# A change to a kernel

A Trainium2 kernel in raw Bass. Each change is traced through the code before it is run; then its result is given, and at the end why.

## The inputs

From the reference program:

~~~python
kernel_name = 'mk_vit_tower_cls_d1_tok_img768_r4_720362'
~~~

The reference program's inputs, by name, type and shape:

~~~text
x: float32 [16, 3, 96, 96]
cls_tok: float32 [1, 1, 192]
L0_tok_W_emb: float32 [768, 192]
L0_tok_b_emb: float32 [192]
L0_tok_pos_embedding: float32 [1, 37, 192]
L0_tok_cls_token: float32 [1, 1, 192]
L0_attn_qkv_w: float32 [576, 192]
L0_attn_out_w: float32 [192, 192]
L0_attn_anchor_q: float32 [1, 12, 192]
L0_attn_w_local: float32 []
L0_attn_w_stride: float32 []
L0_attn_w_global: float32 []
L0_ffn_Wg: float32 [192, 8]
L0_ffn_W1: float32 [8, 192, 768]
L0_ffn_b1: float32 [8, 768]
L0_ffn_W2: float32 [8, 768, 192]
L0_ffn_b2: float32 [8, 192]
~~~

## The kernel

This version passes the check below. Parts that the changes do not touch are left out, as marked.

~~~python
from contextlib import ExitStack
import numpy as np
import concourse.bass as bass
from concourse import mybir
F32 = mybir.dt.float32
F32R = mybir.dt.float32r
I32 = mybir.dt.int32
U32 = mybir.dt.uint32
ALU = mybir.AluOpType
ACT = mybir.ActivationFunctionType
AX = mybir.AxisListType
IMAGES = 16
CH, SIDE, PATCH = 3, 96, 16
GRID = SIDE // PATCH
D = 192
SEQ = GRID * GRID + 2
TOK = IMAGES * SEQ
PER = 3
GTOK = PER * SEQ
GROUPS = -(-IMAGES // PER)
HALF = D // 2
HEADS, HD = 12, 16
HH = HEADS // 2
ANCH = 12
HA = HH * ANCH
TW = 2 * HD
PAIRS = HALF // TW
WIN, STRIDE = 12, 3
KS = 4
KCH = CH * PATCH * PATCH // 128
E, DF = 8, 768
FCH = DF // 128
TOP = 2
SLOTS = 128
REGION = -(-TOK // SLOTS)
EXTRA = (TOP * TOK - 1) // SLOTS
TILES = E + EXTRA
EMPTY = E * REGION
ROW = D + 2
PASS = DF // 2
AHEAD = 4
WARM = 30
HEAD = 128
TAIL = D - HEAD
DIRECT = GROUPS - 3
REPEATS = ((0, 1, 2), (3, 4, 5), (6, 7))
# ... lines 47 to 52 stand in the diff
def group(g):
    n = min(PER, IMAGES - PER * g)
    return g * GTOK, n * SEQ, n
CONSTS = {
    "ident": (128, 128),
    "band": (GTOK + 1, GTOK),
    "blk": (HALF, HALF),
    "ablk": (HA, HALF),
    "vmask": (GTOK, 2 * PER),
    "strided": (GTOK, GTOK),
    "tri": (GTOK, E * E),
    "order": (GTOK, E),
    "before": (GTOK, GTOK),
    "region": (1, E),
    "number": (128, GROUPS + 1),
    "repeat": (SEQ, GTOK),
    "expert": (1, E),
    "full": (1, E * (REGION - 1)),
    "tile": (1, EXTRA * E),
}
OFF = {}
_at = 0
for _n, (_p, _c) in CONSTS.items():
    OFF[_n] = _at
    _at += _c
CONST_COLS = _at
def constants():
    c = np.zeros((128, CONST_COLS), np.float32)
    def put(name, a):
        p, n = CONSTS[name]
        c[:p, OFF[name]:OFF[name] + n] = a.reshape(p, n)
    put("ident", np.eye(128))
    j, s = np.arange(GTOK)[:, None], np.arange(GTOK)[None, :]
    same = j // SEQ == s // SEQ
    band = same & (j >= s - WIN // 2) & (j < s + WIN - WIN // 2)
    pos = np.arange(GTOK) % SEQ
# ... lines 89 to 101 left out
    put("region", e * REGION * SLOTS)
# ... lines 103 to 105 left out
    put("expert", e)
    put("full", e[:, None] * REGION * SLOTS + np.arange(1, REGION)[None, :] * SLOTS)
    put("tile", np.broadcast_to(np.arange(EXTRA)[:, None], (EXTRA, E)))
    return c
def build(nc, x, cls_tok, w_emb, b_emb, pos_emb, cls0, qkv_w, out_w, anchor_q, w_loc, w_str, w_glo,
          wg, w1, b1, w2, b2, consts, out):
    sent = nc.dram_tensor("sent", (EMPTY + 1, SLOTS, ROW), F32).ap()
    sums = nc.dram_tensor("sums", (TOK + SLOTS, D), F32).ap()
    halves = nc.dram_tensor("halves", (2, E, DF), F32).ap()
    with ExitStack() as ctx:
# ... lines 116 to 119 left out
        def sem(name):
            return ctx.enter_context(nc.semaphore(name))
        ps = [ctx.enter_context(nc.psum_tensor(f"ps{i}", [128, 512], F32)) for i in range(8)]
# ... lines 123 to 133 left out
        blank = sb("blank", [SLOTS, ROW])
# ... lines 135 to 137 left out
        own = sb("own", [1, E], I32)
# ... lines 139 to 146 left out
        both = sb("both", [GTOK, GROUPS, E])
# ... lines 148 to 157 left out
        pool(w2_ahead)("w2_ahead", [128, AHEAD, FCH, D])
# ... lines 159 to 205 left out
        w2s = sb("w2s", [128, E, FCH, D])
        w1hi = sb("w1hi", [128, E, 2, DF], F32R)
# ... lines 208 to 211 left out
        tiles = sb("tiles", [1, 4, E])
        ge = sb("ge", [1, 2, EXTRA, E])
        tabf = sb("tabf", [1, 2, EXTRA])
        tab = sb("tab", [1, 2, EXTRA], I32)
        xs = sb("xs", [SLOTS, NS, ROW + TAIL])
        xhi = sb("xhi", [128, 2, 2, SLOTS], F32R)
        xlo = sb("xlo", [128, 2, SLOTS], F32R)
        xend = sb("xend", [END, 2, SLOTS], F32R)
        hid = sb("hid", [SLOTS, DF])
        hidT = sb("hidT", [128, FCH, SLOTS])
        ys = sb("ys", [SLOTS, 2, D])
        def const(name):
            p, n = CONSTS[name]
            return cst[:p, OFF[name]:OFF[name] + n]
        ident = const("ident")
        blk = const("blk")
        ablk = const("ablk")
        band = const("band")
        vmask = const("vmask")
        tri = const("tri")
        strided = const("strided")
        before = const("before")
        ident_in = sem("ident_in")
        consts_in = sem("consts_in")
        x_in = [sem(f"x_in{c}") for c in range(CH)]
        wemb_in = sem("wemb_in")
        qkvw_in = sem("qkvw_in")
        outw_in = sem("outw_in")
        pos_in = sem("pos_in")
        anc_in = sem("anc_in")
        wv_in = sem("wv_in")
        wg_in = sem("wg_in")
        w1_in = sem("w1_in")
        b1_in = sem("b1_in")
        bias_out = sem("bias_out")
# ... lines 247 to 252 stand in the diff
        added = sem("added")
        xs_in = [sem(f"xs_in{i}") for i in range(NS)]
        out_done = sem("out_done")
        pe_patch_turned = sem("pe_patch_turned")
        pe_base = sem("pe_base")
        pe_weights_turned = sem("pe_weights_turned")
        pe_embedded = sem("pe_embedded")
        pe_xhat_turned = sem("pe_xhat_turned")
        pe_qk = sem("pe_qk")
        pe_v = sem("pe_v")
        pe_key_sums = sem("pe_key_sums")
        pe_keys_turned = sem("pe_keys_turned")
        pe_queries_turned = sem("pe_queries_turned")
        pe_on_anchors = sem("pe_on_anchors")
        pe_keys_values = sem("pe_keys_values")
        pe_scores = sem("pe_scores")
        pe_from_anchors = sem("pe_from_anchors")
        pe_heads = sem("pe_heads")
        pe_projected = sem("pe_projected")
        pe_x2_turned = sem("pe_x2_turned")
        pe_logits = sem("pe_logits")
        pe_places = sem("pe_places")
        pe_counts = sem("pe_counts")
        pe_combine_turned = sem("pe_combine_turned")
        pe_out_bias = sem("pe_out_bias")
        pe_tile_turned = sem("pe_tile_turned")
        pe_hidden = sem("pe_hidden")
        pe_hidden_turned = sem("pe_hidden_turned")
        pe_answers = sem("pe_answers")
        dv = sem("dv")
        dv_qx_zero = sem("dv_qx_zero")
        dv_eps = sem("dv_eps")
        dv_posb_zero = sem("dv_posb_zero")
        dv_class_zero = sem("dv_class_zero")
        dv_one = sem("dv_one")
# ... lines 288 to 301 left out
        dv_windows = sem("dv_windows")
        dv_h2 = sem("dv_h2")
        dv_x2 = sem("dv_x2")
        dv_top = sem("dv_top")
        dv_logits = sem("dv_logits")
        dv_places = sem("dv_places")
        dv_both = sem("dv_both")
        dv_row = sem("dv_row")
        dv_combine = sem("dv_combine")
        dv_count = sem("dv_count")
        dv_tab = sem("dv_tab")
        dv_first = sem("dv_first")
        dv_w1_low = sem("dv_w1_low")
        dv_x_low = sem("dv_x_low")
        dv_hidden = sem("dv_hidden")
        dv_hidden_turned = sem("dv_hidden_turned")
        ac_patch_rows = sem("ac_patch_rows")
        ac_patches = sem("ac_patches")
        ac_band_exp = sem("ac_band_exp")
        ac_anchor_exp = sem("ac_anchor_exp")
        ac_base = sem("ac_base")
        ac_root = sem("ac_root")
        ac_weights = sem("ac_weights")
        ac_anchor_sum = sem("ac_anchor_sum")
        ac_xhat_turned = sem("ac_xhat_turned")
        ac_exp = sem("ac_exp")
        ac_v = sem("ac_v")
        ac_keys_turned = sem("ac_keys_turned")
        ac_local_queries = sem("ac_local_queries")
        ac_strided_queries = sem("ac_strided_queries")
        ac_global_queries = sem("ac_global_queries")
        ac_from_anchors = sem("ac_from_anchors")
        ac_heads = sem("ac_heads")
        ac_x2_turned = sem("ac_x2_turned")
        ac_weight_exp = sem("ac_weight_exp")
# ... lines 337 to 342 stand in the diff
        gp = sem("gp")
        gp_anchors = sem("gp_anchors")
        gp_ktok_one = sem("gp_ktok_one")
        gp_blank = sem("gp_blank")
        gp_own = sem("gp_own")
        gp_route_zero = sem("gp_route_zero")
        gp_bias_split = sem("gp_bias_split")
        gp_vexp_zero = sem("gp_vexp_zero")
        gp_blocks_zero = sem("gp_blocks_zero")
        gp_masked_values = sem("gp_masked_values")
        gp_head_values = sem("gp_head_values")
        gp_row = sem("gp_row")
        block = ctx.enter_context(nc.Block())
        def patches_of(wh, k):
            return xT[:, k, :].rearrange("p (b s) -> p b s", s=SEQ)[:, :, 2:SEQ].rearrange(
                "p b (i w) -> p w i b", w=GRID)[:, 3 * wh:3 * wh + 3]
        def patch_rows(c, wh):
            return xr[:, 3 * wh:3 * wh + 3, c * PATCH:(c + 1) * PATCH, :]
        def image_rows(c, wh):
            return ximg[:, c, :, 3 * PATCH * wh:3 * PATCH * (wh + 1)].rearrange("p y (w x) -> p w y x", x=PATCH)
        def load_rows(engine, c, i):
            engine.dma_start(ximg[i * IMAGES:(i + 1) * IMAGES, c].rearrange("p y w -> p (y w)"),
                             x.rearrange("b c (i y) w -> c i b (y w)", y=PATCH)[c, i]).then_inc(x_in[c], 16)
        def turned(u):
            return ps[u % 4][:, 0:3 * ROWS].rearrange("p (w i b) -> p w i b", w=3, b=IMAGES)
        def own_columns(g, kind, imgs):
            return qx[:, g % 2, kind].rearrange("p i (b x) -> p i b x", x=GTOK + SEQ)[:, :, 0:imgs, 0:SEQ]
        def xhat_bank(g):
            return ps[7] if g >= 4 else ps[g % 2]
        def by_image(bank, n, imgs):
            return bank.rearrange("p (i t) -> p i t", i=2)[:, :, 0:n].rearrange("p i (b s) -> p i b s", s=SEQ)
        w1lo = w1s[:].bitcast(F32R)
        def patches_over(engine):
            engine.wait_ge(pe_patch_turned, 2 * KCH)
        def turning_over(engine):
            engine.wait_ge(pe_weights_turned, 6)
            engine.wait_ge(pe_base, 1)
        def embedding_over(engine):
            engine.wait_ge(pe_embedded, GROUPS)
        def attention_over(engine):
            engine.wait_ge(pe_heads, GROUPS)
        @block.sync
        def _(sp):
            for c in range(CH):
                if c == CH - 1:
                    sp.dma_start(wemb[:], w_emb.rearrange("(k p) c -> p k c", p=128)).then_inc(wemb_in, 16)
                for i in range(GRID):
                    if i % 3 < 2:
                        load_rows(sp, c, i)
            sp.dma_start(cst[:, 128:], consts[:, 128:]).then_inc(consts_in, 16)
            sp.wait_ge(dv_posb_zero, 1)
            sp.dma_start(posa[0:1, :], cls_tok.rearrange("a b d -> (a b) d")).then_inc(pos_in, 16)
            sp.dma_start(posa[1:SEQ, :], pos_emb[0]).then_inc(pos_in, 16)
            sp.dma_start(posb[1:2, :], cls0.rearrange("a b d -> (a b) d")).then_inc(pos_in, 16)
            sp.dma_start(posb[2:SEQ, :], b_emb.partition_broadcast(SEQ - 2)).then_inc(pos_in, 16)
            sp.dma_start(qkvw[:], qkv_w.rearrange("(r p) c -> p r c", p=HALF)).then_inc(qkvw_in, 16)
            sp.dma_start(outw[:], out_w.rearrange("(r p) c -> p r c", p=HALF)).then_inc(outw_in, 16)
            sp.dma_start(wgs[:], wg.rearrange("(i p) e -> p i e", p=HALF)).then_inc(wg_in, 16)
            sp.dma_start(b2s[:], b2).then_inc(wg_in, 16)
            sp.wait_ge(x_in[CH - 1], 16 * GRID)
            sp.wait_ge(wemb_in, 16)
            sp.dma_start(b1s[:], b1).then_inc(b1_in, 16)
            sp.dma_start(w1s[TAIL:END, :, 1, :], b1.partition_broadcast(END - TAIL)).then_inc(b1_in, 16)
            for e in range(0, E, 2):
                sp.dma_start(w1s[:, e:e + 2, 0], w1[e:e + 2, 0:HEAD].rearrange("e p f -> p e f")).then_inc(w1_in, 16)
                sp.dma_start(w1s[0:TAIL, e:e + 2, 1], w1[e:e + 2, HEAD:D].rearrange("e p f -> p e f")).then_inc(w1_in, 16)
            sp.wait_ge(gp_blank, 1)
            sp.dma_start(sent.rearrange("r p c -> p r c"),
# ... lines 411 to 417 stand in the diff
            sp.wait_ge(b1_in, 32)
            sp.dma_start(halves[0], b1hi[:].bitcast(F32)).then_inc(bias_out, 16)
            sp.dma_start(halves[1], b1lo[:].bitcast(F32)).then_inc(bias_out, 16)
            sp.wait_ge(bias_out, 32)
# ... lines 422 to 429 stand in the diff
                sp.dma_start(w1hi[TAIL:128, e, 1, :].bitcast(F32), w1hi[0:TAIL, e, 1, :].bitcast(F32)).then_inc(dup_in[batch], 16)
            for e in REPEATS[0]:
                repeat_high(e)
            sp.wait_ge(sent_in, 16 * TOP * GROUPS)
            def load_tile(j):
                if j < E:
                    source = sent[j * REGION]
                else:
                    place_of = sp.value_load(tab[0:1, 1, j - E:j - E + 1], min_val=0, max_val=EMPTY)
                    source = sent[bass.ds(place_of, 1)].rearrange("r p c -> (r p) c")
                sp.dma_start(xs[:, j % NS, 0:D], source[:, 0:D]).then_inc(xs_in[j % NS], 16)
                sp.dma_start(xs[:, j % NS, D:], source[:, HEAD:]).then_inc(xs_in[j % NS], 16)
            for j in range(NS):
                load_tile(j)
            for e in REPEATS[1]:
                repeat_high(e)
            for g in range(GROUPS):
# ... lines 447 to 452 stand in the diff
            for j in range(NS, TILES):
                sp.wait_ge(pe_tile_turned, j - NS + 1)
                sp.wait_ge(added, 16 * (j - NS + 1))
                load_tile(j)
            sp.wait_ge(added, 16 * TILES)
            flat = out.rearrange("b s d -> (b s) d")
            sp.dma_start(flat.rearrange("(q r) c -> q (r c)", q=IMAGES),
                         sums[0:TOK].rearrange("(q r) c -> q (r c)", q=IMAGES)).then_inc(out_done, 16)
            sp.wait_ge(out_done, 16)
        @block.tensor
        def _(pe):
            def hold_clock(bank, count):
                for _ in range(count):
                    pe.matmul(bank[:, 0:128], ones[:], ones[:], start=True, stop=True)
            def hold_clock_aside(bank, count):
                for _ in range(count):
                    pe.matmul(bank[96:128, 0:128], ones[:, 0:32], ones[:], start=True, stop=True)
            pe.wait_ge(dv_one, 1)
            hold_clock(ps[4], WARM)
            pe.wait_ge(ident_in, 16)
            def turn_patches(k):
                for wh in range(2):
                    u = 2 * k + wh
                    if wh:
                        pe.wait_ge(ac_patch_rows, k // 2 + 1)
                    else:
                        pe.wait_ge(dv_patch_rows, k // 2 + 1)
                    if u >= 4:
                        pe.wait_ge(ac_patches if wh else dv_patches, k - 1)
                    for w in range(3):
                        last = pe.transpose(ps[u % 4][:, w * ROWS:(w + 1) * ROWS],
                                            xr[:, 3 * wh + w, 8 * k:8 * k + 8, :].rearrange("p y x -> p (y x)"),
                                            ident[0:ROWS, 0:ROWS])
                    last.then_inc(pe_patch_turned, 1)
            def embed_part(g, k):
# ... lines 488 to 500 left out
            for k in range(KCH):
                turn_patches(k)
                if k == 1:
                    hold_clock(ps[4], 10)
                if k >= 2:
                    first_parts(k - 2)
                if k == 3:
                    hold_clock(ps[4], 4)
# ... lines 509 to 511 left out
            for k, part in enumerate((posa, posb)):
# ... lines 513 to 545 left out
            def xhat_turn(g):
# ... lines 547 to 551 left out
                elif g >= 2:
# ... lines 553 to 558 left out
            hold_clock(ps[1], 2)
            xhat_turn(0)
            hold_clock(ps[1], 2)
            def project_qkv(g):
# ... lines 563 to 569 left out
                elif g == 1:
# ... lines 571 to 716 left out
                pe.matmul(ps[4][0:n, 0:E], before[0:n, 0:n], both[0:n, g, :], start=True, stop=False)
                pe.matmul(ps[4][0:n, 0:E], ones[:, 0:n], run[:, g, :], start=False, stop=True).then_inc(pe_places, 1)
            def turn_combine(gs):
                pe.wait_ge(dv_combine, gs[-1] + 1)
                if gs[0] == 0:
                    pe.wait_ge(dv_keys_values, 2 * GROUPS)
                else:
                    pe.wait_ge(ac_combine_turned, 1)
                for g in gs:
                    n = group(g)[1]
                    last = pe.transpose(ps[5][0:E, (g - gs[0]) * GTOK:(g - gs[0]) * GTOK + n], comb[0:n, g, :], ident[0:n, 0:n])
                last.then_inc(pe_combine_turned, 1)
            def output_biases(gs):
                pe.wait_ge(ac_combine_turned, 1 if gs[0] == 0 else 2)
                if gs[0] == 0:
                    pe.wait_ge(dv_windows, 4 * GROUPS)
                    pe.wait_ge(ac_heads, GROUPS)
                else:
                    pe.wait_ge(dv_places, GROUPS)
                for g in gs:
                    t0, n, _ = group(g)
                    pe.matmul(ps[(6, 7, 4)[g // 2]][0:n, (g % 2) * 256:(g % 2) * 256 + D], cT[:, t0:t0 + n], b2s[:],
                              start=True, stop=True).then_inc(pe_out_bias, 1)
            for t in range(GROUPS + 5):
                if t == 3:
                    pe.wait_ge(wg_in, 32)
                if 0 <= t - 3 < GROUPS:
                    through_anchors(t - 3)
                for m in range(4):
                    if t == 3 and m == 2:
                        hold_clock_aside(ps[5], 10)
                    if t == GROUPS + 2:
                        if m == 0:
                            pe.wait_ge(ac_keys_turned, GROUPS)
                        hold_clock(ps[3], 3)
# ... lines 752 to 759 stand in the diff
                    if m == 0 and 0 <= t - 1 < GROUPS:
                        key_sums(t - 1)
                        turn_keys(t - 1)
                    if m == 0 and 1 <= t < 4:
                        xhat_turn(t + 1)
                    if m == 1 and 0 <= t - 2 < GROUPS:
                        turn_queries(t - 2)
                    if m == 1 and t == 3:
                        xhat_turn(5)
                    if m == 0 and t == GROUPS + 3:
                        hold_clock(ps[3], 3)
                    if m < 2 and 0 <= t - 4 < GROUPS:
                        outputs(t - 4, m)
                    if m == 0 and t == GROUPS + 3:
                        hold_clock(ps[3], 1)
# ... lines 775 to 799 stand in the diff
                    embed(t + 3)
                if t < GROUPS:
                    project_qkv(t)
                if t == 0:
                    turn_anchors()
# ... lines 805 to 819 stand in the diff
                    pe.wait_ge(dv_x_low, j - 1)
                pe.transpose(ps[j % 2][:, 0:SLOTS], xs[:, j % NS, 0:HEAD], ident)
                pe.transpose(ps[j % 2][:, SLOTS:2 * SLOTS],
                             xs[:, j % NS, HEAD:D + TAIL],
# ... lines 824 to 845 stand in the diff
                    pe.wait_ge(dv_hidden_turned, j)
                for c in range(2):
                    pe.wait_ge(dv_hidden if c else ac_hidden, j + 1)
                    for k in range(3):
                        last = pe.transpose(ps[4 + c][:, k * 128:(k + 1) * 128],
                                            hid[:, (3 * c + k) * 128:(3 * c + k + 1) * 128], ident)
                    last.then_inc(pe_hidden_turned, 1)
            def answers(j, expert):
                if j >= 2:
                    pe.wait_ge(ac_answers, j - 1)
                pe.wait_ge(ac_hidden_turned, j + 1)
                pe.wait_ge(dv_hidden_turned, j + 1)
                for k in range(FCH):
                    last = pe.matmul(ps[6 + j % 2][:, 0:D], hidT[:, k, :],
# ... lines 860 to 871 stand in the diff
                    pe.wait_ge(dv_w1_low, j + 1)
# ... lines 873 to 887 stand in the diff
                    turn_tokens(j + 2)
                if j == 0:
                    pe.wait_ge(dv_first, GROUPS)
                if j < TILES:
                    turn_hidden(j)
        @block.vector
        def _(ve):
            links = [0]
            def link(ins):
                links[0] += 1
                ins.then_inc(dv, 1)
                ve.wait_ge(dv, links[0])
            ve.memset(ones[:], 1.0).then_inc(dv_one, 1)
            ve.memset(posb[0:1, :], 0.0).then_inc(dv_posb_zero, 1)
            ve.memset(xT[:].rearrange("p k (b s) -> p k b s", s=SEQ)[:, :, :, 0:2], 0.0).then_inc(dv_class_zero, 1)
            ve.memset(epsv[:], EPS_LN).then_inc(dv_eps, 1)
            ve.memset(minus[:], -1.0)
            ve.memset(xhT[HALF:HALF + 1, 0, :], 1.0)
            ve.memset(wT[HALF:HALF + 1, 0, 0:2 * D], 1.0).then_inc(dv_plus_one, 1)
            ve.memset(qx[:], 0.0).then_inc(dv_qx_zero, 1)
            ve.wait_ge(dv_class_zero, 1)
            def anchor_features():
                ve.wait_ge(anc_in, 32)
                ve.tensor_scalar(anc[1][:], anc[0][:], 0.0, None, ALU.min).then_inc(dv_anchors, 1)
                ve.wait_ge(ac_anchor_exp, 1)
                ve.scalar_tensor_tensor(anc[3][:], anc[0][:], 0.0, anc[2][:], ALU.max, ALU.add).then_inc(dv_anchors, 1)
            for c in range(CH):
                ve.wait_ge(x_in[c], 16 * GRID)
                ve.tensor_copy(patch_rows(c, 0), image_rows(c, 0)).then_inc(dv_patch_rows, 1)
                for k in (2 * c, 2 * c + 1):
                    ve.wait_ge(pe_patch_turned, 2 * k + 1)
                    ve.tensor_copy(patches_of(0, k), turned(2 * k)).then_inc(dv_patches, 1)
                if c == 1:
                    anchor_features()
            def blend_from_largest():
# ... lines 923 to 1000 left out
            def own_blocks(g, i):
# ... lines 1002 to 1007 left out
                for r in range(PAIRS):
                    c = slice(TW * r, TW * (r + 1))
# ... lines 1010 to 1157 left out
            attention_over(ve)
            link(ve.tensor_scalar(xend[TAIL:BIAS_LO], ones[TAIL:BIAS_LO, 0:2].unsqueeze(2).broadcast_to([BIAS_LO - TAIL, 2, SLOTS]),
                                  0.0, None, ALU.mult))
            for r in (TAIL, BIAS_LO):
                link(ve.tensor_copy(xend[r:r + 1], ones[r:r + 1, 0:2].unsqueeze(2).broadcast_to([1, 2, SLOTS])))
            def weights_low(e):
                ve.wait_ge(ac_w1_high, e + 1)
                ve.tensor_tensor(w1lo[:, e, 0], w1s[:, e, 0], w1hi[:, e, 0].bitcast(F32), ALU.subtract)
                ve.tensor_tensor(w1lo[0:TAIL, e, 1], w1s[0:TAIL, e, 1], w1hi[0:TAIL, e, 1].bitcast(F32),
                                 ALU.subtract).then_inc(dv_w1_low, 1)
            ve.wait_ge(pe_counts, 1)
            ve.tensor_copy(counts[:], ps[0][0:1, 0:E]).then_inc(dv_count, 1)
            ve.wait_ge(dv_count, 1)
            weights_low(0)
            weights_low(1)
            count, start, end, rest = (tiles[:, k, :] for k in range(4))
            link(ve.tensor_tensor(full[:], counts[:].unsqueeze(2).broadcast_to([1, E, REGION - 1]),
                                  const("full").rearrange("p (e r) -> p e r", e=E), ALU.is_gt))
            link(ve.tensor_reduce(count, full[:], AX.X, ALU.add))
            link(ve.tensor_tensor(ge[:, 0, 0:E, :], count.unsqueeze(1).broadcast_to([1, E, E]),
                                  tri[0:1].rearrange("p (a b) -> p a b", a=E), ALU.mult))
            link(ve.tensor_reduce(start, ge[:, 0, 0:E, :], AX.X, ALU.add))
            link(ve.tensor_tensor(end, start, count, ALU.add))
            link(ve.tensor_scalar(rest, count, -1.0, float(REGION), ALU.mult, ALU.add))
            number = const("tile").rearrange("p (j e) -> p j e", e=E)
            link(ve.tensor_tensor(ge[:, 0], number, end.unsqueeze(1).broadcast_to([1, EXTRA, E]), ALU.is_ge))
            link(ve.tensor_tensor(ge[:, 1], ge[:, 0], rest.unsqueeze(1).broadcast_to([1, EXTRA, E]), ALU.mult))
            link(ve.tensor_reduce(tabf[:], ge[:], AX.X, ALU.add))
            link(ve.tensor_tensor(tabf[:, 1, :], tabf[:, 1, :], number[:, :, 0], ALU.add))
            link(ve.tensor_scalar(tabf[:, 0, :], tabf[:, 0, :], float(E - 1), None, ALU.min))
            link(ve.tensor_scalar(tabf[:, 1, :], tabf[:, 1, :], 1.0, float(EMPTY), ALU.add, ALU.min))
            ve.tensor_copy(tab[:], tabf[:]).then_inc(dv_tab, 1)
            def tokens_low(j):
                ve.wait_ge(ac_x_high, j + 1)
                if j >= 2:
                    ve.wait_ge(pe_hidden, 2 * (j - 1))
# ... lines 1194 to 1206 stand in the diff
                    ve.wait_ge(pe_hidden_turned, 2 * j)
                ve.tensor_scalar(hid[:, PASS:DF], ps[3][:, 0:PASS], 0.0, None, ALU.max).then_inc(dv_hidden, 1)
                if j + 2 < TILES:
                    tokens_low(j + 2)
                ve.wait_ge(pe_hidden_turned, 2 * j + 2)
                if j >= 1:
                    ve.wait_ge(pe_answers, j)
                ve.tensor_copy(hidT[:, 3:6, :].rearrange("p k t -> p (k t)"), ps[5][:, 0:PASS]).then_inc(dv_hidden_turned, 1)
                if j + 2 < E:
                    weights_low(j + 2)
        @block.scalar
        def _(ac):
            ac.dma_start(cst[:, 0:128], consts[:, 0:128]).then_inc(ident_in, 16)
            for c in range(CH):
                for i in range(GRID):
                    if i % 3 == 2:
                        load_rows(ac, c, i)
            ac.wait_ge(dv_one, 1)
            ac.activation(lead[:], ones[0:1, 0:1], ACT.Exp)
            ac.wait_ge(dv_class_zero, 1)
            for c in range(CH):
                ac.wait_ge(x_in[c], 16 * GRID)
                ac.activation(patch_rows(c, 1), image_rows(c, 1), ACT.Copy).then_inc(ac_patch_rows, 1)
                for k in (2 * c, 2 * c + 1):
                    ac.wait_ge(pe_patch_turned, 2 * k + 2)
                    ac.activation(patches_of(1, k), turned(2 * k + 1), ACT.Copy).then_inc(ac_patches, 1)
                if c == 1:
                    ac.wait_ge(dv_anchors, 1)
                    ac.activation(anc[2][:], anc[1][:], ACT.Exp).then_inc(ac_anchor_exp, 1)
                    ac.activation(lead[:], ones[0:1, 0:1], ACT.Sqrt)
            ac.wait_ge(pe_base, 1)
            ac.activation(hbase[:], ps[5][0:GTOK, 0:D], ACT.Copy).then_inc(ac_base, 1)
            ac.wait_ge(dv_eps, 1)
            def root(g, layer):
                t0, n, _ = group(g)
                ac.wait_ge(dv_moments, GROUPS * layer + g + 1)
                ac.activation(rstd[0:n, g:g + 1], mv[0:n, g, 1:2], ACT.Sqrt, bias=epsv[0:n, :]).then_inc(ac_root, 1)
            def xhat_out(g):
                t0, n, _ = group(g)
                ac.wait_ge(pe_xhat_turned, g + 1)
                ac.activation(xhT[0:HALF, :, t0:t0 + n],
                              xhat_bank(g)[0:HALF, 0:2 * GTOK].rearrange("p (i t) -> p i t", i=2)[:, :, 0:n],
                              ACT.Copy).then_inc(ac_xhat_turned, 1)
            def weights_out(m):
                i, r3 = m // 2, m % 2
                ac.wait_ge(pe_weights_turned, m + 1)
                ac.activation(wT[0:HALF, i, 288 * r3:288 * (r3 + 1)], ps[2 + m][0:HALF, 0:288], ACT.Copy).then_inc(ac_weights, 1)
# ... lines 1254 to 1262 left out
            def anchors_out():
                ac.wait_ge(pe_weights_turned, 5)
                ac.activation(woT[:].rearrange("p i c -> p (i c)"), ps[4][0:HALF, 0:2 * D], ACT.Copy).then_inc(ac_weights, 1)
                ac.wait_ge(pe_weights_turned, 6)
                ac.activation(aqs[:], ps[5][0:GTOK, 160:160 + D], ACT.Copy).then_inc(ac_anchor_sum, 1)
                ac.activation(aq[:].rearrange("p i c -> p (i c)"), ps[5][0:HALF, 0:2 * HA], ACT.Copy).then_inc(ac_weights, 1)
            def heads_out(g):
# ... lines 1270 to 1273 left out
                ac.activation(oT[:, g % 2, :, 0:n],
                              ps[7][0:HALF, 0:2 * GTOK].rearrange("p (i t) -> p i t", i=2)[:, :, 0:n], ACT.Copy).then_inc(ac_heads, 1)
            def spread(g):
# ... lines 1277 to 1281 left out
                for hh in range(HH):
                    ins = ac.activation(qlb[:, g % 2, :, hh, 0:n], turned_q, ACT.Copy, scale=blk[:, hh * HD:hh * HD + 1])
# ... lines 1284 to 1286 left out
                ac.activation(own_columns(g, 0, imgs), by_image(ps[2][0:HALF, 2 * GTOK:4 * GTOK], n, imgs), ACT.Copy).then_inc(ac_strided_queries, 1)
# ... lines 1288 to 1290 left out
                ac.activation(qgT[:, g % 2, :, 0:n],
                              ps[1][0:HALF, 0:2 * GTOK].rearrange("p (i t) -> p i t", i=2)[:, :, 0:n], ACT.Copy).then_inc(ac_global_queries, 1)
# ... lines 1293 to 1297 left out
            def x2_out(g):
# ... lines 1299 to 1302 left out
                ac.activation(x2T[:, g % 2, :, 0:n],
                              ps[1][0:HALF, 0:2 * GTOK].rearrange("p (i t) -> p i t", i=2)[:, :, 0:n],
                              ACT.Copy).then_inc(ac_x2_turned, 1)
            ac.wait_ge(dv_qx_zero, 1)
            patches_over(ac)
            def combine_out(c):
                lo, hi = 4 * c * GTOK, (4 * GTOK, TOK)[c]
                ac.wait_ge(pe_combine_turned, c + 1)
                ac.activation(cT[:, lo:hi], ps[5][0:E, 0:hi - lo], ACT.Copy).then_inc(ac_combine_turned, 1)
            def weights_high(e):
                ac.activation(w1hi[:, e, 0], w1s[:, e, 0], ACT.Copy)
                ac.activation(w1hi[0:TAIL, e, 1], w1s[0:TAIL, e, 1], ACT.Copy).then_inc(ac_w1_high, 1)
            for t in range(GROUPS + 5):
                if 0 <= t - 1 < GROUPS:
# ... lines 1317 to 1320 left out
                    ac.activation(kT[:, (t - 1) % 3, :, 0:n],
                                  ps[3][0:HALF, 0:2 * GTOK].rearrange("p (i t) -> p i t", i=2)[:, :, 0:n], ACT.Copy).then_inc(ac_keys_turned, 1)
# ... lines 1323 to 1333 left out
                if t == GROUPS + 3:
# ... lines 1335 to 1337 left out
                    weight(GROUPS - 2)
                    root(GROUPS - 1, 1)
                    combine_out(0)
                    x2_out(GROUPS - 1)
                    weight(GROUPS - 1)
                if 0 <= t - 5 < GROUPS - 2:
                    x2_out(t - 5)
                if 0 <= t - 3 < GROUPS:
                    g = t - 3
                    t0, n, imgs = group(g)
                    ac.wait_ge(pe_from_anchors, g + 1)
                    if g >= 2:
                        ac.wait_ge(pe_heads, g - 1)
                    ac.activation(own_columns(g, 1, imgs), by_image(ps[0][0:HALF, 0:2 * GTOK], n, imgs), ACT.Copy).then_inc(ac_from_anchors, 1)
                if 0 <= t - 6 < GROUPS - 3:
                    weight(t - 6)
                if t < GROUPS:
                    t0, n, _ = group(t)
                    ac.wait_ge(pe_qk, t + 1)
                    if t >= 1:
                        ac.wait_ge(dv_features, t)
                    ac.activation(qkexp[0:n, :], ps[2][0:n, 0:2 * D], ACT.Exp, bias=minus[0:n, :]).then_inc(ac_exp, 1)
                    ac.wait_ge(pe_v, t + 1)
                    if t >= 3:
                        ac.wait_ge(gp_head_values, 2 * (t - 2))
                    ac.activation(vtok[0:n, t % 3, :], ps[3][0:n, 0:D], ACT.Copy).then_inc(ac_v, 1)
                if t == 0:
                    anchors_out()
                    xhat_out(1)
                    root(2, 0)
                    turning_over(ac)
                if t + 3 < GROUPS:
                    root(t + 3, 0)
                if 0 <= t - 4 < GROUPS - 1:
                    root(t - 4, 1)
# ... lines 1373 to 1385 stand in the diff
                    ac.wait_ge(added, 16 * (j - 1))
# ... lines 1387 to 1393 stand in the diff
                ac.wait_ge(pe_hidden, 2 * j + 1)
                if j >= 1:
                    ac.wait_ge(pe_hidden_turned, 2 * j - 1)
                ac.activation(hid[:, 0:PASS], ps[2][:, 0:PASS], ACT.Relu).then_inc(ac_hidden, 1)
                if j >= 1:
                    weigh(j - 1)
                if j + 2 < TILES:
                    tokens_high(j + 2)
                if j + 6 < E:
                    weights_high(j + 6)
                ac.wait_ge(pe_hidden_turned, 2 * j + 1)
                if j >= 1:
                    ac.wait_ge(pe_answers, j)
                ac.activation(hidT[:, 0:3, :].rearrange("p k t -> p (k t)"), ps[4][:, 0:PASS], ACT.Copy).then_inc(ac_hidden_turned, 1)
            weigh(TILES - 1)
        @block.gpsimd
        def _(po):
            linked = {}
            for k, w in enumerate((w_loc, w_str, w_glo)):
                po.dma_start(wv[:, k:k + 1], w.partition_broadcast(GTOK)).then_inc(wv_in, 16)
            for i in range(2):
                po.dma_start(anc[0][:, i, :], anchor_q.rearrange("o a (b d) -> (o a b) d", d=HD)[i * HA:(i + 1) * HA, :]).then_inc(anc_in, 16)
            def link(ins, signal=gp):
                linked[id(signal)] = linked.get(id(signal), 0) + 1
                ins.then_inc(signal, 1)
                po.wait_ge(signal, linked[id(signal)])
            po.wait_ge(dv_anchors, 2)
            po.wait_ge(consts_in, 16)
            for i in range(2):
                link(po.tensor_tensor(aqT[:, i], anc[3][:, i, :].unsqueeze(1).broadcast_to([HA, HH, HD]),
                                      ablk.rearrange("p (a d) -> p a d", d=HD), ALU.mult), gp_anchors)
            link(po.memset(ktok[96:GTOK + 1], 1.0), gp_ktok_one)
            link(po.memset(blank[:, 0:D + 1], 0.0))
            link(po.tensor_copy(blank[:, D + 1:ROW].bitcast(U32), const("number")[:, GROUPS:GROUPS + 1]), gp_blank)
            link(po.tensor_copy(own[:], const("expert")), gp_own)
# ... lines 1429 to 1484 left out
            for j in range(TILES):
# ... lines 1486 to 1488 left out
                po.indirect_dma_start(sums, bass.IndirectOffsetOnAxis(ap=xs[:, j % NS, D + TAIL + 1:].bitcast(U32), axis=0),
# ... lines 1490 to 1509 left out
~~~

## The check

Each version is built for the chip and then run in the instruction-level simulator with its race detector on. The run must end, and the outputs must be finite and agree with the reference within bounds. A version can fail by a data race, a semaphore race, a deadlock, NaN or inf, wrong values, a read of memory that it has not written, or a refusal by the build. The simulator fills memory that was never written with NaN and refuses most reads of bytes that still belong to an earlier tile. The race detector takes semaphore waits and drains, with what follows from them, as order. Queue order serves between TensorE's matmuls and transposes, except in the row-tile case below; on another engine it does not order a compute instruction's write after an earlier compute instruction's read, whatever the distance. It also counts as data races, when nothing orders them, two engines on one PSUM bank and 32-partition quadrant, reads included; two matmuls from different row tiles of one tiling mode into one bank and quadrant; and two Pool instructions in which different Q7 cores both read or both write the same 16 partitions, the cores being counted from each operand's start partition. A wait on an engine's compute instruction covers its earlier compute instructions. Most reads of SBUF or PSUM bytes last written under another tensor's name are refused, padding included.

## Change 1, to the kernel above

~~~diff
--- before.py
+++ after.py
@@ -47,6 +47,7 @@
 BIAS_LO = 96
 END = BIAS_LO + 1
 NS = 6
+FIXED = 4
 EPS_LN = 1e-5
 EPS_DEN = 1e-6
 ROWS = IMAGES * GRID
@@ -247,6 +248,7 @@
         bias_in = sem("bias_in")
         dup_in = [sem(f"dup_in{i}") for i in range(len(REPEATS))]
         w2_in = sem("w2_in")
+        w2_late = sem("w2_late")
         sent_blank = sem("sent_blank")
         sent_in = sem("sent_in")
         sums_in = sem("sums_in")
@@ -337,6 +339,7 @@
         ac_combine_turned = sem("ac_combine_turned")
         ac_w1_high = sem("ac_w1_high")
         ac_x_high = sem("ac_x_high")
+        ac_x_end = sem("ac_x_end")
         ac_hidden = sem("ac_hidden")
         ac_hidden_turned = sem("ac_hidden_turned")
         ac_answers = sem("ac_answers")
@@ -411,7 +414,7 @@
                          blank[:].unsqueeze(1).broadcast_to([SLOTS, EMPTY + 1, ROW])).then_inc(sent_blank, 16)
             sp.dma_start(sums[TOK:], blank[:, 0:D]).then_inc(sums_in, 16)
             def load_w2(e):
-                sp.dma_start(w2s[:, e], w2[e].rearrange("(k p) c -> p k c", p=128)).then_inc(w2_in, 16)
+                sp.dma_start(w2s[:, e], w2[e].rearrange("(k p) c -> p k c", p=128)).then_inc(w2_in if e < AHEAD else w2_late, 16)
             for e in range(AHEAD):
                 load_w2(e)
             sp.wait_ge(gp_bias_split, 2)
@@ -422,8 +425,6 @@
             sp.dma_start(w1s[TAIL:TAIL + 1, :, 1, :], halves[0:1]).then_inc(bias_in, 16)
             sp.dma_start(w1s[BIAS_LO:END, :, 1, :], halves[1:2]).then_inc(bias_in, 16)
             attention_over(sp)
-            for e in range(AHEAD, E):
-                load_w2(e)
             def repeat_high(e):
                 sp.wait_ge(ac_w1_high, e + 1)
                 batch = [e in b for b in REPEATS].index(True)
@@ -447,6 +448,8 @@
                 t0, n, _ = group(g)
                 sp.wait_ge(dv_first, g + 1)
                 sp.dma_start(sums[t0:t0 + n, :], first[0:n, g, :]).then_inc(sums_in, 16)
+            for e in range(AHEAD, E):
+                load_w2(e)
             for e in REPEATS[2]:
                 repeat_high(e)
             sp.wait_ge(dv_tab, 1)
@@ -752,8 +755,6 @@
                     if 0 <= t - 3 < GROUPS:
                         if m % 2 == 0:
                             keys_values(t - 3, m // 2)
-                        elif t < GROUPS + 2:
-                            hold_clock_aside(ps[5], 3)
                         scores(t - 3, m)
                     if m == 0 and t == 2:
                         hold_clock(ps[5], 4)
@@ -775,25 +776,18 @@
                         x2_turn(GROUPS - 2)
                         hold_clock(ps[3], 3)
                         places(GROUPS - 3)
-                    if m == 2 and t == GROUPS + 4:
-                        hold_clock(ps[3], 8)
                     if m == 2:
                         if 0 <= t - 3 < GROUPS:
                             from_anchors(t - 3)
                         if t - 5 == GROUPS - 1 or 0 <= t - 5 < GROUPS - 2:
                             x2_turn(t - 5)
-                if t >= GROUPS + 3:
-                    hold_clock(ps[3], 1)
                 if 0 <= t - 5 < GROUPS:
                     logits(t - 5)
-                if t == GROUPS + 3:
-                    hold_clock(ps[3], 1)
                 if 0 <= t - 6 < GROUPS - 3:
                     places(t - 6)
                 if 0 <= t - 4 < GROUPS:
                     project_out(t - 4)
                 if t == GROUPS + 3:
-                    hold_clock(ps[3], 2)
                     places(GROUPS - 2)
                     turn_combine(range(4))
                 if 1 <= t < GROUPS - 3:
@@ -805,15 +799,12 @@
                     xhat_turn(1)
                     embed(2)
                     embed(3)
-            hold_clock(ps[3], 6)
             places(GROUPS - 1)
             pe.wait_ge(dv_both, 2 * GROUPS)
             pe.matmul(ps[0][0:1, 0:E], ones[:, 0:1], run[:, GROUPS, :], start=True, stop=True).then_inc(pe_counts, 1)
             output_biases(range(4))
             turn_combine(range(4, GROUPS))
-            hold_clock(ps[3], 3)
             output_biases(range(4, GROUPS))
-            hold_clock(ps[3], 26)
             def turn_tokens(j):
                 pe.wait_ge(xs_in[j % NS], 32 * (j // NS + 1))
                 if j >= 2:
@@ -824,22 +815,25 @@
                              ident).then_inc(pe_tile_turned, 1)
             def of_expert(weights, expert):
                 return weights[:, bass.ds(expert, 1)].rearrange("p e f -> p (e f)")
-            def hidden(j, expert):
-                pe.wait_ge(ac_x_high, j + 1)
-                pe.wait_ge(dv_x_low, j + 1)
-                for c in range(2):
-                    if j >= 1:
-                        pe.wait_ge(dv_hidden if c else ac_hidden, j)
-                    cols = slice(c * PASS, (c + 1) * PASS)
-                    products = ((xhi[:, j % 2, 0, :], w1hi[:, :, 0, cols]),
-                                (xlo[:, j % 2, :], w1hi[:, :, 0, cols]),
-                                (xhi[:, j % 2, 0, :], w1lo[:, :, 0, cols]),
-                                (xhi[:, j % 2, 1, :], w1hi[:, :, 1, cols]),
-                                (xend[:, j % 2, :], w1lo[0:END, :, 1, cols]))
-                    for n, (xx, ww) in enumerate(products):
-                        last = pe.matmul(ps[2 + c][:, 0:PASS], xx, of_expert(ww, expert),
-                                         start=(n == 0), stop=(n == len(products) - 1))
-                    last.then_inc(pe_hidden, 1)
+            def hidden(j, expert, c):
+                if c == 0:
+                    pe.wait_ge(ac_x_high, j + 1)
+                if j >= 1:
+                    pe.wait_ge(dv_hidden if c else ac_hidden, j)
+                cols = slice(c * PASS, (c + 1) * PASS)
+                products = ((xhi[:, j % 2, 0, :], w1hi[:, :, 0, cols]),
+                            (xhi[:, j % 2, 0, :], w1lo[:, :, 0, cols]),
+                            (xend[:, j % 2, :], w1lo[0:END, :, 1, cols]),
+                            (xlo[:, j % 2, :], w1hi[:, :, 0, cols]),
+                            (xhi[:, j % 2, 1, :], w1hi[:, :, 1, cols]))
+                for n, (xx, ww) in enumerate(products):
+                    if c == 0 and n == 2:
+                        pe.wait_ge(ac_x_end, j + 1)
+                    if c == 0 and n == 3:
+                        pe.wait_ge(dv_x_low, j + 1)
+                    last = pe.matmul(ps[2 + c][:, 0:PASS], xx, of_expert(ww, expert),
+                                     start=(n == 0), stop=(n == len(products) - 1))
+                last.then_inc(pe_hidden, 1)
             def turn_hidden(j):
                 if j >= 1:
                     pe.wait_ge(ac_hidden_turned, j)
@@ -860,12 +854,13 @@
                                      of_expert(w2s[:, :, k, :], expert),
                                      start=(k == 0), stop=(k == FCH - 1))
                 last.then_inc(pe_answers, 1)
+            pe.wait_ge(gp_own, 1)
+            experts = {}
+            for j in range(FIXED):
+                experts[j] = pe.value_load(own[0:1, j:j + 1], min_val=0, max_val=E - 1)
             pe.wait_ge(dv_count, 1)
             turn_tokens(0)
-            turn_tokens(1)
-            pe.wait_ge(gp_own, 1)
             pe.wait_ge(bias_in, 32)
-            experts = {}
             for j in range(TILES + 1):
                 if j < E:
                     pe.wait_ge(ac_w1_high, j + 1)
@@ -873,15 +868,21 @@
                     for batch, repeated in enumerate(REPEATS):
                         if j == repeated[0]:
                             pe.wait_ge(dup_in[batch], 16 * len(repeated))
-                    experts[j] = pe.value_load(own[0:1, j:j + 1], min_val=0, max_val=E - 1)
+                    if j >= FIXED:
+                        experts[j] = pe.value_load(own[0:1, j:j + 1], min_val=0, max_val=E - 1)
                 elif j < TILES:
                     if j == E:
                         pe.wait_ge(dv_tab, 1)
                     experts[j] = pe.value_load(tab[0:1, 0, j - E:j - E + 1], min_val=0, max_val=E - 1)
                 if j < TILES:
-                    hidden(j, experts[j])
+                    hidden(j, experts[j], 0)
+                    if j == 0:
+                        turn_tokens(1)
+                    hidden(j, experts[j], 1)
                 if j == 1:
-                    pe.wait_ge(w2_in, 16 * E)
+                    pe.wait_ge(w2_in, 16 * AHEAD)
+                if j == AHEAD + 1:
+                    pe.wait_ge(w2_late, 16 * (E - AHEAD))
                 if j >= 1:
                     answers(j - 1, experts[j - 1])
                 if j + 2 < TILES:
@@ -1194,13 +1195,15 @@
                 ve.tensor_tensor(xlo[:, j % 2, :], ps[j % 2][:, 0:SLOTS], xhi[:, j % 2, 0].bitcast(F32), ALU.subtract)
                 ve.tensor_tensor(xhi[TAIL:128, j % 2, 1, :], ps[j % 2][TAIL:128, SLOTS:2 * SLOTS],
                                  xhi[TAIL:128, j % 2, 1].bitcast(F32), ALU.subtract).then_inc(dv_x_low, 1)
-            tokens_low(0)
-            tokens_low(1)
-            for g in range(GROUPS):
+            def first_sum(g):
                 t0, n, _ = group(g)
                 ve.wait_ge(pe_out_bias, 2 * (g // 2) + 2)
                 ve.tensor_tensor(first[0:n, g, :], ps[(6, 7, 4)[g // 2]][0:n, (g % 2) * 256:(g % 2) * 256 + D],
                                  h[0:n, g, :], ALU.add).then_inc(dv_first, 1)
+            for g in range(GROUPS):
+                first_sum(g)
+            tokens_low(0)
+            tokens_low(1)
             for j in range(TILES):
                 ve.wait_ge(pe_hidden, 2 * j + 2)
                 if j >= 1:
@@ -1373,13 +1376,16 @@
                 if t >= GROUPS + 3:
                     weights_high(t - GROUPS - 2)
             weights_high(3)
+            combine_out(1)
             weights_high(4)
             def tokens_high(j):
                 ac.wait_ge(pe_tile_turned, j + 1)
                 if j >= 2:
                     ac.wait_ge(pe_hidden, 2 * (j - 1))
-                ac.activation(xhi[:, j % 2], ps[j % 2][:, 0:2 * SLOTS].rearrange("p (i t) -> p i t", i=2), ACT.Copy)
-                ac.activation(xend[0:TAIL, j % 2, :], ps[j % 2][0:TAIL, SLOTS:2 * SLOTS], ACT.Copy).then_inc(ac_x_high, 1)
+                ac.activation(xhi[:, j % 2], ps[j % 2][:, 0:2 * SLOTS].rearrange("p (i t) -> p i t", i=2),
+                              ACT.Copy).then_inc(ac_x_high, 1)
+                ac.wait_ge(ac_x_high, j + 1)
+                ac.activation(xend[0:TAIL, j % 2, :], xhi[0:TAIL, j % 2, 1].bitcast(F32), ACT.Copy).then_inc(ac_x_end, 1)
             def weigh(j):
                 ac.wait_ge(pe_answers, j + 1)
                 if j >= 2:
@@ -1387,7 +1393,6 @@
                 ac.activation(ys[:, j % 2, :], ps[6 + j % 2][:, 0:D], ACT.Copy,
                               scale=xs[:, j % NS, D + TAIL:D + TAIL + 1]).then_inc(ac_answers, 1)
             weights_high(5)
-            combine_out(1)
             tokens_high(0)
             tokens_high(1)
             for j in range(TILES):
~~~

### Trace

1. The hunks in order.
- `FIXED = 4`; new semaphores `w2_late`, `ac_x_end`.
- `load_w2`: experts 0..3 raise `w2_in`, 4..7 raise `w2_late`.
- SP: late `load_w2` moves from after `attention_over(sp)` to after the `sums` stores.
- PE: `hold_clock` on ps[3] and `hold_clock_aside` on ps[5] removed in several places.
- `hidden` split by half `c`, products reordered, waits on `ac_x_high`, `ac_x_end`, `dv_x_low` staggered; banks ps[2], ps[3].
- `value_load` of `own` for j<4 hoisted; `turn_tokens(1)` moved between the halves of `hidden(0)`; `w2` waits split.
- DVE: `first_sum` for all groups before `tokens_low(0)`, `(1)`.
- ACT: `combine_out(1)` earlier; `tokens_high` raises `ac_x_high` on the `xhi` copy, and `xend` is copied from `xhi` instead of PSUM.

2. Numbers. SEQ=38, TOK=608, GROUPS=6, EXTRA=1215//128=9, TILES=17, TAIL=64, END=97, AHEAD=4.

3. w2 counts. `w2_in` gets 4×16=64 and PE waits `16 * AHEAD`=64 at j=1; `w2_late` gets 64 and PE waits 64 at j=5. Both are full counts, so no partial sum of increments meets them. `answers(j - 1)` at j=1..4 uses experts 0..3; j=5 uses expert 4, just after the `w2_late` wait. Tiles 8..16 take table experts, all after j=5.

4. The weights are reached by `of_expert(w2s[:, :, k, :], expert)` with a register declared `min_val=0, max_val=E - 1`. Can answers(0..3) collide with the late DMA writes of `w2s[:, 4:8]`? `own` is a copy of `const("expert")`, that is 0..7, so the bytes read at run time are `w2s[:, 0:4]`, disjoint from the late destination. Whether the detector judges the resolved address or the declared range, the Trainium skill does not say; an instruction-level run resolves the register, and on resolved bytes there is no overlap.

5. Late loads against aliased storage. They still follow `attention_over(sp)` on SP, and now also `sent_in` ≥ 192 and `dv_first` ≥ 6, so the waits before the write of `w2s[:, 4:8]` only grow. The allocation lines are left out.

6. Deadlock on the late loads? SP needs `dv_first` ≥ 6, from DVE after `pe_out_bias` ≥ 6, from PE `output_biases(range(4, 6))`, which waits `ac_combine_turned` ≥ 2. `combine_out(1)` now follows `weights_high(3)` and waits `pe_combine_turned` ≥ 2. `turn_combine(range(4, 6))` waits `dv_combine` ≥ 6 and `ac_combine_turned` ≥ 1. DVE raises `dv_combine` in the left-out part, ahead of `weights_low(0)`. Only `weights_high(4)`, `(5)` are pushed behind it; SP's `repeat_high(4)`, `(5)` wait for them, after `load_tile(0..5)`, and nothing before PE's `turn_combine` waits on SP at that point. No cycle.

7. DVE order. `first_sum(0..5)` waits `pe_out_bias` 2,2,4,4,6,6; PE issues all output biases before `turn_tokens(0)`, needing nothing from `tokens_low`. It reads ps[6], ps[7], ps[4]; `pe.wait_ge(dv_first, GROUPS)` at j=0 stands before `turn_hidden(0)` (ps[4], ps[5]) and `answers(0)` (ps[6]). ACT's read of ps[5] in `combine_out(1)` is covered by the `ac_combine_turned` ≥ 2 wait.

8. First trips. PE: `turn_tokens(0)` → `pe_tile_turned`=1. ACT `tokens_high(0)` → `ac_x_high`=1, `ac_x_end`=1, then blocks in `tokens_high(1)` on `pe_tile_turned` ≥ 2. DVE `tokens_low(0)` → `dv_x_low`=1. PE j=0 waits `ac_w1_high` ≥ 1, `dv_w1_low` ≥ 1, `dup_in[0]` ≥ 48 (SP issues these before the `sent_in` wait), runs `hidden(0, ·, 0)`, then `turn_tokens(1)`, which frees ACT. `hidden(0, ·, 1)` raises `pe_hidden` to 2; two increments per tile are kept, so the waits `2 * j + 1`, `2 * j + 2`, `2 * (j - 1)` keep their meaning. At j=16 nothing new is waited beyond `ac_x_end` ≥ 17, given by `tokens_high(16)` at ACT's j=14.

9. ps[1] in the moved `turn_tokens(1)`: it comes later on PE than before, after every wait it had. For j ≥ 2, `turn_tokens(j)` overwrites ps[j%2] after `dv_x_low` ≥ j−1; DVE had waited `ac_x_high` ≥ j−1, now raised by ACT's only read of that bank. ACT and DVE therefore never share the bank: the `xend` copy no longer touches PSUM.

10. The new `xend` copy. It reads `xhi[0:64, j%2, 1]` after `ac.wait_ge(ac_x_high, j + 1)`, which closes the same-engine read-after-write that the Trainium skill, VectorE: DVE Perf Modes, warns about. DVE runs alongside, writing `xlo`, another tensor, and `xhi[TAIL:128, j%2, 1]`, partitions 64..127, disjoint from 0..63. Write-after-read: ACT rewrites `xhi[:, j%2]` at j+2 after `pe_hidden` ≥ 2(j+1); PE's `hidden(j, ·, 0)` waited `ac_x_end` ≥ j+1 before that increment, so the earlier `xend` read is ordered through PE. The same wait frees `xend[:, j%2]` and DVE's reads of `xhi`, via `dv_x_low` ≥ j+1.

11. PE reads. Products 0,1 read `xhi[:, j%2, 0]`, written by ACT only (`ac_x_high`). Product 2 reads `xend[0:97]`: rows 0..63 under `ac_x_end`; rows 64..96 are DVE's linked writes. Is the `dv_x_low` wait needed for them? The loop head waits `dv_w1_low` ≥ 1, raised after those links, which closes it. Products 3,4 read `xlo` and `xhi[:, j%2, 1]` after `dv_x_low` ≥ j+1. Half 1 follows all three waits. Values: `xend` was the rounded PSUM columns 128..255, rows 0..63; `xhi[0:64, ·, 1]` holds that same rounding, and rounding again leaves it. The sum has the same five terms, `start` on the first, all with 128 output partitions. The operand form `.bitcast(F32)` in SBUF with an F32R output is an ordinary ScalarE read and write, element-aligned.

12. Row tiles. Product 2 has K=97 from partition 0, the others K=128 from partition 0: the same tile origin, now mid-group, with no second row tile.

13. Removed warm-up matmuls carry no waits and no increments; `pe.wait_ge(ac_keys_turned, GROUPS)` stays. They wrote ps[3][:, 0:128] and ps[5][96:128, 0:128]. Does a later read depend on them? `hidden` half 1 writes all of `ps[3][:, 0:PASS]` with `start`; ps[5] quadrant 3 is still written by the kept `hold_clock_aside(ps[5], 10)` and `turn_hidden` writes all 128 partitions. The attention reads of ps[5] are left out. ps[3]'s first write in `hidden(0, ·, 1)` follows the kept `ac_keys_turned` wait, as the removed `hold_clock(ps[3], 26)` did.

14. Hoisted `value_load`s follow `pe.wait_ge(gp_own, 1)`. Four registers are live early; `experts` held all values in both versions, and the number of loads is unchanged at 17.

15. Weighing. No cycle, partial semaphore wait or unordered access follows from the printed lines. The riskiest new accesses are the late write of `w2s[:, 4:8]` beside register-addressed reads, closed by `pe.wait_ge(w2_late, 16 * (E - AHEAD))` and the values in `own`, and ACT's read of `xhi`, closed by `ac.wait_ge(ac_x_high, j + 1)` and `pe.wait_ge(ac_x_end, j + 1)`. The forecast is a pass, with a data race as the remaining possibility.

Verdict before the run: it passes the check (chance of passing: 80 in 100).

### Result

The version passed the check.

## Why change 1 passed

A near version failed with a data race:

~~~text
PsumBankConflict: PSUM bank conflict (core 0): DVE READ(ps0) and the earlier Activation READ(ps0) both use PSUM bank 0, partitions 0-31, and nothing orders them: the earlier instruction is Activation instruction #152 and engine DVE is only synchronized with Activation instructions through #151.
Prior Instruction I-4418 : ACT Activation out=[dt.float32r@xend_set:[[256, 64], [1, 128]]] in=[dt.float32@ps0_set+128:[[512, 64], [1, 128]], 0, 1, 0] func=ActivationFunctionType.Copy  update:S[ac_x_end]++1
[cut]
~~~

From that version to this one:

~~~diff
--- before.py
+++ after.py
@@ -810,5 +810,4 @@
                 if j >= 2:
                     pe.wait_ge(dv_x_low, j - 1)
-                    pe.wait_ge(ac_x_end, j - 1)
                 pe.transpose(ps[j % 2][:, 0:SLOTS], xs[:, j % NS, 0:HEAD], ident)
                 pe.transpose(ps[j % 2][:, SLOTS:2 * SLOTS],
@@ -1386,5 +1385,6 @@
                 ac.activation(xhi[:, j % 2], ps[j % 2][:, 0:2 * SLOTS].rearrange("p (i t) -> p i t", i=2),
                               ACT.Copy).then_inc(ac_x_high, 1)
-                ac.activation(xend[0:TAIL, j % 2, :], ps[j % 2][0:TAIL, SLOTS:2 * SLOTS], ACT.Copy).then_inc(ac_x_end, 1)
+                ac.wait_ge(ac_x_high, j + 1)
+                ac.activation(xend[0:TAIL, j % 2, :], xhi[0:TAIL, j % 2, 1].bitcast(F32), ACT.Copy).then_inc(ac_x_end, 1)
             def weigh(j):
                 ac.wait_ge(pe_answers, j + 1)
~~~

The weak place is the earlier `ac_x_high`. It now rises on the `xhi` copy, the first of ACT's two instructions in `tokens_high`, and DVE's `tokens_low(j)` starts reading `ps[j % 2]` on `ve.wait_ge(ac_x_high, j + 1)`. In the starting kernel the increment sat on the `xend` copy, so it covered both ACT reads of the bank.

The near version moved the increment but kept `xend` reading PSUM. Its message names that copy (I-4418, `ps0` into `xend`, updating `ac_x_end`) as Activation instruction #152, while DVE was synchronized only through #151, likely the `xhi` copy. The DVE read is likely the `xlo` subtract, which covers partitions 0-31. The rule stands in the message and in the Trainium skill, PSUM — Partial Sum Buffer: two engines on one bank and quadrant collide, reads included.

This version holds because the copy reads `xhi[0:TAIL, j % 2, 1].bitcast(F32)` in SBUF, leaving ACT one read of the bank. `ac.wait_ge(ac_x_high, j + 1)` orders that read after the `xhi` write. DVE meanwhile writes `xhi[TAIL:128, j % 2, 1]`, partitions 64 to 127, apart from 0 to 63. The dropped `pe.wait_ge(ac_x_end, j - 1)` is unneeded: `dv_x_low` ≥ j−1 follows `ac_x_high` ≥ j−1. Behaviour on a chip: not run.

The trace in hindsight. Step 9 decided it, with step 10 closing the new `xhi` read. One phrase in step 8 is loose: "SP issues these before the `sent_in` wait" holds for `dup_in[0]` alone; `ac_w1_high` is raised by ACT's `weights_high`, `dv_w1_low` by DVE's `weights_low`.

The pass settles step 4's doubt: the late `w2s` loads beside register-addressed reads were not reported. Steps 5 and 13 rested on left-out lines and said so; step 6 placed `dv_combine` in the left-out part without seeing it; step 11 assumed that rounding twice changes nothing, and the outputs stayed within bounds.

To carry over. When a semaphore increment moves from an engine's last read of a PSUM bank to an earlier instruction, list every engine that waits on it and check that no later access to the same bank and quadrant is left uncovered, reads included. If that later read is moved to an SBUF copy the same engine just wrote, check for a wait between the two.
